# A change to a kernel

A Trainium2 kernel in raw Bass. Each change is traced through the code before it is run; then its result is given, and at the end why.

## The inputs

From the reference program:

~~~python
kernel_name = 'mk_adj_preln_d2_adj_r2_b6f35d'
~~~

The reference program's inputs, by name, type and shape:

~~~text
x: float32 [16, 512, 384]
adj: bool [16, 512, 512]
L0_gnn_W: float32 [12, 384, 32]
L0_gnn_b: float32 [32]
L0_gnn_w_src: float32 [12, 32, 1]
L0_gnn_w_dst: float32 [12, 32, 1]
L0_gnn_H_w: float32 [384, 384]
L0_gnn_H_b: float32 [384]
L1_gnn_Wq: float32 [384, 384]
L1_gnn_bq: float32 [384]
L1_gnn_Wk: float32 [384, 384]
L1_gnn_bk: float32 [384]
L1_gnn_Wv: float32 [384, 384]
L1_gnn_bv: float32 [384]
L1_gnn_Wf: float32 [384, 384]
L1_gnn_bf: float32 [384]
~~~

## The kernel

This version passes the check below. Parts that the changes do not touch are left out, as marked.

~~~python
from contextlib import ExitStack
import concourse.bass as bass
from concourse import mybir
F32, F32R, BF16, U8 = mybir.dt.float32, mybir.dt.float32r, mybir.dt.bfloat16, mybir.dt.uint8
ALU = mybir.AluOpType
ACT = mybir.ActivationFunctionType
AX_X = mybir.AxisListType.X
P = 128
NBATCH, N, D = 16, 512, 384
NT = N // P
KT = D // P
GH, GE = 12, 32
PAIRS = GH // 2
AH, AE = 6, 64
APAIRS = AH // 2
EPS = 1e-5
SLOPE = 0.2
# ... lines 18 to 21 left out
        self.parity = c % 2
# ... lines 23 to 29 left out
        self.sem, self.per_batch = sem, per_batch
        self.credit = 2 * per_batch
    def done(self, batch, n):
        return batch.j * (2 * self.per_batch) + ((batch.c + 2) * self.per_batch + n)
# ... lines 34 to 37 left out
    def sem(self, batch):
        return self.sems[batch.parity]
    def done(self, batch):
        return batch.half() * (16 * self.count) + 32 * self.count
# ... lines 42 to 52 left out
def graph_phase(nc, x, adj, w, b, w_src, w_dst, h_w, h_b, x1):
    with ExitStack() as ctx:
        def sb(name, shape, dt=F32):
            return ctx.enter_context(nc.sbuf_tensor("g_" + name, shape, dt))
        def sem(name):
            return ctx.enter_context(nc.semaphore("g_" + name))
        def steps(name, per_batch):
            return Steps(sem(name), per_batch)
        ident = sb("ident", [P, P])
        identb = sb("identb", [P, P], BF16)
        w_hi, w_lo = sb("w_hi", [P, KT, D], F32R), sb("w_lo", [P, KT, D], F32R)
        hw_hi, hw_lo = sb("hw_hi", [P, KT, D], F32R), sb("hw_lo", [P, KT, D], F32R)
        wsd = sb("wsd", [P, KT, P])
        select = sb("select", [P, GH, P], F32R)
        ones_r = sb("ones_r", [P, P], F32R)
        hb_rows = sb("hb_rows", [P, D], F32R)
        hb32 = sb("hb32", [P, D])
        bias1 = sb("bias1", [P, D])
        minus_half = sb("minus_half", [P, NT])
        xin = [sb(f"xin{i}", [P, NT, D]) for i in range(2)]
        xh = [sb(f"xh{i}", [P, NT, D]) for i in range(2)]
        adj8 = [sb(f"adj8_{i}", [P, NT, N], U8) for i in range(2)]
        adjb = sb("adjb", [P, NT, N], BF16)
        adjT = [sb(f"adjT{i}", [P, NT, N], BF16) for i in range(2)]
        deg = sb("deg", [P, NT])
        lone = [sb(f"lone{i}", [P, NT]) for i in range(2)]
        stats = sb("stats", [P, NT, 6])
# ... lines 80 to 86 stand in the diff
        th = sb("th", [P, NT, D])
        hs = sb("hs", [P, NT, D])
        gate = [sb(f"gate{i}", [P, NT, D]) for i in range(2)]
        thT = sb("thT", [P, KT, N])
        ext = sb("ext", [P, 8])
        s_clip = sb("s_clip", [P, N])
        g_row = sb("g_row", [P, N])
        g_rows = [sb(f"g_rows{i}", [P, N], F32R) for i in range(2)]
        qb_rows = sb("qb_rows", [P, N])
        qb = [sb(f"qb{i}", [P, NT, 44]) for i in range(2)]
        h2 = [sb(f"h2_{i}", [P, NT, GH, GE + 1]) for i in range(2)]
        hmean = [sb(f"hmean{i}", [P, D]) for i in range(2)]
# ... lines 99 to 106 left out
        feat = [sb(f"feat{i}", [P, NT, D]) for i in range(2)]
        ex = sb("ex", [P, NT, D])
# ... lines 109 to 111 left out
        ps_f = [ctx.enter_context(nc.psum_tensor(f"g_ps_f{i}", [P, 512], F32)) for i in range(3)]
        weights_in, consts_in = sem("weights_in"), sem("consts_in")
# ... lines 114 to 120 stand in the diff
        adj_cast = steps("adj_cast", NT)
        stat_done = steps("stat_done", NT)
        mv_done = steps("mv_done", NT)
        var_eps = steps("var_eps", 1)
        rstd_done = steps("rstd_done", 1)
        shift_done = steps("shift_done", 1)
        h0_done = steps("h0_done", NT)
        xh_done = steps("xh_done", 1)
        hT_ready = steps("hT_ready", KT)
        hi_done = steps("hi_done", KT)
        lo_done = steps("lo_done", KT)
        adjT_ready = steps("adjT_ready", NT)
        adjT_done = steps("adjT_done", NT)
# ... lines 134 to 136 left out
        h_ready = steps("h_ready", NT)
        th_done = steps("th_done", NT)
        hs_done = steps("hs_done", NT)
        z_ready = steps("z_ready", NT)
# ... lines 141 to 146 stand in the diff
        ext_done = steps("ext_done", 7)
        clip_done = steps("clip_done", 1)
        qbrow_done = steps("qbrow_done", 2)
        grow_done = steps("grow_done", 1)
        ghi_done = steps("ghi_done", 1)
        glo_done = steps("glo_done", 1)
        qbT_ready = steps("qbT_ready", 1)
        qb_done = steps("qb_done", 1)
        h2_done = steps("h2_done", 2)
        g_ready = steps("g_ready", GH)
        g_done = steps("g_done", GH)
        prob_done = steps("prob_done", GH * NT)
        prob_used = steps("prob_used", GH * NT)
        oT_done = steps("oT_done", PAIRS)
        out_ready = steps("out_ready", PAIRS)
        dn_done = steps("dn_done", PAIRS)
# ... lines 163 to 179 stand in the diff
        place = {use[0]: n for n, use in enumerate(front_uses)}
        def bank(name, i=0):
            return ps_f[place[(name, i)] % 3]
        def wait_bank(pe, batch, name, i=0):
            n = place[(name, i)] - 3
            for done, count in front_uses[n % len(front_uses)][1:]:
                pe.wait_ge(done.sem, done.done(batch, count if n >= 0 else count - done.per_batch))
# ... lines 187 to 189 left out
        def _(sp):
# ... lines 191 to 195 left out
            def load(batch):
                p = batch.parity
                sp.wait_ge(adj_cast.sem, adj_cast.done(batch, -NT))
                sp.sem_inc(alone_sp, 1)
                sp.dma_start(adj8[p][:, :, :], adj[batch.index, :, :].rearrange("(t p) m -> p t m", p=P)
                             ).then_inc(adj_in.sem(batch), 16)
                sp.wait_ge(h0_done.sem, h0_done.done(batch, -NT))
                sp.sem_inc(alone_sp, 1)
                sp.wait_ge(xh_done.sem, xh_done.done(batch, -1))
                sp.sem_inc(alone_sp, 1)
# ... lines 206 to 212 stand in the diff
            def slot(att, front, tail):
                if front is not None:
                    load(front)
                if tail is not None:
                    store(tail)
            run_slots(sp, slot)
            for c in (NBATCH - 2, NBATCH - 1):
                sp.wait_ge(x1_out.sem(Batch(0, c)), x1_out.done(Batch(0, c)))
# ... lines 221 to 227 stand in the diff
            pool.memset(wsd[:, :, :], 0.0).then_inc(const_made, 1)
            pool.memset(hb32[:, :], 0.0).then_inc(const_made, 1)
            pool.wait_ge(const_made, 4)
            pool.affine_select(out=ident[:, :], in_=ident[:, :], compare_op=ALU.not_equal, fill=1.0,
                               base=0, pattern=[[-1, P]], channel_multiplier=1).then_inc(const_made, 1)
            pool.affine_select(out=self32[:, :, :], in_=self32[:, :, :], compare_op=ALU.not_equal, fill=1.0,
                               base=0, pattern=[[-1, GH], [0, P]], channel_multiplier=1).then_inc(const_made, 1)
# ... lines 235 to 239 left out
            for r in range(4):
                for src, at in ((w_src, 0), (w_dst, 32), (w_dst, 64)):
                    cols = flat[GE * r:GE * (r + 1), r + at:r + at + 2 * (P + 4) + 1:P + 4]
                    pool.dma_start(cols, src.rearrange("(q r) e o -> r e (q o)", r=4)[r, :, :],
                                   allow_slow_non_contiguous=True).then_inc(consts_in, 16)
            pool.dma_start(hb32[0:1, :], h_b.rearrange("(o n) -> o n", o=1)).then_inc(consts_in, 16)
            pool.dma_start(hb32[32:33, :], h_b.rearrange("(o n) -> o n", o=1)).then_inc(consts_in, 16)
            pool.dma_start(bias1[:, :].rearrange("p (a e) -> p a e", a=GH),
# ... lines 248 to 270 stand in the diff
            act.activation(hw_hi[:, :, :], stage[:, 1], ACT.Identity).then_inc(const_hi, 1)
            act.wait_ge(const_made, 8)
            act.activation(select[:, :, :], self32[:, :, :], ACT.Identity).then_inc(const_hi, 1)
            act.activation(identb[:, :], ident[:, :], ACT.Identity).then_inc(const_hi, 1)
            def front_cast(f):
                p = f.parity
                act.wait_ge(adj_in.sem(f), adj_in.done(f))
                act.wait_ge(adjT_ready.sem, adjT_ready.done(f, 0))
                act.wait_ge(lone_done.sem, lone_done.done(f, 0))
                for t in range(NT):
# ... lines 281 to 294 stand in the diff
                act.wait_ge(cshi_done.sem, cshi_done.done(f, 0))
                for k in range(KT):
# ... lines 297 to 330 stand in the diff
                act.wait_ge(ext_done.sem, ext_done.done(f, 7))
                act.wait_ge(qbT_ready.sem, qbT_ready.done(f, 0))
                act.activation(qb_rows[32:32 + GH, :], rows[32:32 + GH, :], ACT.Exp,
                               bias=ext[32:32 + GH, 2:3], scale=SLOPE - 1.0).then_inc(qbrow_done.sem, 1)
                act.activation(qb_rows[64:64 + GH, :], rows[64:64 + GH, :], ACT.Exp,
                               bias=ext[64:64 + GH, 3:4]).then_inc(qbrow_done.sem, 1)
                act.wait_ge(clip_done.sem, clip_done.done(f, 1))
                act.wait_ge(glo_done.sem, glo_done.done(f, 0))
# ... lines 339 to 345 stand in the diff
                act.activation(g_all[:, h % 4], ps_g[h % 2][:, :], ACT.Copy).then_inc(g_done.sem, 1)
            def slot(att, f, tail):
                if att is not None:
                    spread(att, 0)
                    spread(att, 1)
                for pr in range(PAIRS):
# ... lines 352 to 371 stand in the diff
            for s in (hT_ready, adjT_ready, h_ready, z_ready, hm_ready, thT_ready, rows_ready, qbT_ready,
                      g_ready, prob_used, out_ready):
                pe.sem_inc(s.sem, s.credit)
# ... lines 375 to 378 left out
            def split_product(out, pairs, bias=None):
                terms = []
                for a_hi, a_lo, b_hi, b_lo in pairs:
                    terms += [(a_hi, b_hi), (a_hi, b_lo), (a_lo, b_hi)]
                if bias is not None:
                    terms.append(bias)
                for n, (lhs, rhs) in enumerate(terms):
                    mm = pe.matmul(out, lhs, rhs, start=n == 0, stop=n == len(terms) - 1)
                return mm
            def front_transpose(f):
                for k in range(KT):
                    wait_bank(pe, f, "hT", k)
# ... lines 391 to 398 stand in the diff
                    pe.wait_ge(adj_cast.sem, adj_cast.done(f, NT))
                    for t in range(NT):
# ... lines 401 to 418 stand in the diff
                split_product(bank("hm")[:, 0:D], [(cs_hi[:, k], cs_lo[:, k], w_hi[:, k], w_lo[:, k])
                                                   for k in range(KT)]).then_inc(hm_ready.sem, 1)
            def front_thT(f):
                for k in range(KT):
                    wait_bank(pe, f, "thT", k)
                    for t in range(NT):
                        pe.wait_ge(th_done.sem, th_done.done(f, t + 1))
                        mm = pe.transpose(bank("thT", k)[:, t * P:(t + 1) * P], th[:, t, k * P:(k + 1) * P],
                                          ident[:, :])
                    mm.then_inc(thT_ready.sem, 1)
            def front_rows(f):
                wait_bank(pe, f, "rows")
                pe.wait_ge(thT_done.sem, thT_done.done(f, KT))
                for k in range(KT):
                    mm = pe.matmul(bank("rows")[:, :], wsd[:, k], thT[:, k], start=k == 0, stop=k == KT - 1)
                mm.then_inc(rows_ready.sem, 1)
            def front_qbT(f):
                wait_bank(pe, f, "qbT")
                pe.wait_ge(qbrow_done.sem, qbrow_done.done(f, 2))
                for t in range(NT):
# ... lines 439 to 445 stand in the diff
                    pe.wait_ge(glo_done.sem, glo_done.done(b, 1))
                pe.wait_ge(g_done.sem, g_done.done(b, h - 1))
                pe.matmul(ps_g[h % 2][:, :], select[:, h], g_rows[b.parity][:, :], start=True, stop=True
                          ).then_inc(g_ready.sem, 1)
            def turn(b, pr):
                pe.wait_ge(oT_done.sem, oT_done.done(b, pr + 1))
                pe.wait_ge(feat_done.sem, feat_done.done(b, pr))
                for t in range(NT):
                    mm = pe.transpose(ps_t[:, t], oT[pr % 2][:, t * P:(t + 1) * P], ident[:, :])
                mm.then_inc(out_ready.sem, 1)
            def slot(att, f, tail):
# ... lines 457 to 459 left out
                for pr in range(PAIRS):
                    if att is not None:
# ... lines 462 to 464 left out
                        if pr == 0:
                            pe.wait_ge(h2_done.sem, h2_done.done(att, 2))
                        pe.wait_ge(oT_done.sem, oT_done.done(att, pr - 1))
                        for m in range(NT):
                            for a in range(2):
                                h = 2 * pr + a
                                n = 8 * pr + 2 * m + a
                                pe.wait_ge(prob_done.sem, prob_done.done(att, n + 1))
# ... lines 473 to 488 stand in the diff
            dve.memset(g_rows[1][:, :].bitcast(F32), 0.0).then_inc(const_lo, 1)
            dve.memset(ps_o[0][:, :], 0.0).then_inc(const_lo, 1)
            dve.memset(ps_o[1][:, :], 0.0).then_inc(const_lo, 1)
            dve.memset(ones_r[:, :].bitcast(F32), 1.0).then_inc(const_lo, 1)
            dve.wait_ge(const_hi, 4)
            dve.tensor_tensor(w_lo[:, :, :], stage[:, 0], w_hi[:, :, :], ALU.subtract).then_inc(const_lo, 1)
            dve.tensor_tensor(hw_lo[:, :, :], stage[:, 1], hw_hi[:, :, :], ALU.subtract).then_inc(const_lo, 1)
# ... lines 496 to 503 left out
            def front_norm(f):
                p = f.parity
                dve.wait_ge(x_in.sem(f), x_in.done(f))
                for t in range(NT):
                    dve.bn_stats(stats[:, t], xin[p][:, t]).then_inc(stat_done.sem, 1)
                dve.wait_ge(rstd_done.sem, rstd_done.done(f, 0))
                dve.wait_ge(shift_done.sem, shift_done.done(f, 0))
                for t in range(NT):
                    dve.wait_ge(stat_done.sem, stat_done.done(f, t + 1))
                    dve.sem_inc(alone_dve, 1)
# ... lines 514 to 519 stand in the diff
                                         op0=ALU.mult, op1=ALU.mult).then_inc(shift_done.sem, 1)
            def front_transposed(f):
                dve.wait_ge(z_ready.sem, z_ready.done(f, 0))
                for k in range(KT):
# ... lines 524 to 529 stand in the diff
                                  ).then_inc(lone_done.sem, 1)
                dve.wait_ge(cshi_done.sem, cshi_done.done(f, 1))
                dve.scalar_tensor_tensor(out=cs_lo[:, :, :],
                                         in0=colsum[:, :].unsqueeze(2).broadcast_to([P, KT, P]),
                                         scalar=1.0 / N, in1=cs_hi[:, :, :], op0=ALU.mult, op1=ALU.subtract
                                         ).then_inc(cslo_done.sem, 1)
            def front_rows(f):
                rows = bank("rows")
# ... lines 538 to 554 left out
                dve.tensor_scalar(s_clip[0:GH, :], rows[0:GH, :], ext[0:GH, 4:5], ext[0:GH, 5:6],
                                  ALU.max, ALU.min).then_inc(clip_done.sem, 1)
            def front_split_g(f):
                p = f.parity
                dve.wait_ge(grow_done.sem, grow_done.done(f, 1))
                dve.wait_ge(g_ready.sem, g_ready.done(f, -GH))
                dve.tensor_copy(g_rows[p][0:GH, :], g_row[0:GH, :]).then_inc(ghi_done.sem, 1)
# ... lines 562 to 589 stand in the diff
                        dve.wait_ge(prob_used.sem, prob_used.done(b, n - 7))
                        dve.scalar_tensor_tensor(out=prob[:, n % 8], in0=g_all[:, h % 4],
                                                 scalar=qb[p][:, m, h:h + 1], in1=adjT[p][:, m],
                                                 op0=ALU.max, op1=ALU.mult).then_inc(prob_done.sem, 1)
            def normalise(b, pr):
                p = b.parity
# ... lines 596 to 603 left out
                dve.wait_ge(feat_done.sem, feat_done.done(b, pr))
                dve.reciprocal(rdn[:, :, :], dn[:, :, :]).then_inc(rdn_done.sem, 1)
                dve.wait_ge(rdn_done.sem, rdn_done.done(b, pr + 1))
                out = feat[p][:, :, 64 * pr:64 * (pr + 1)].rearrange("p t (a e) -> p t a e", a=2)
                src = ps_t[:, :, :].rearrange("p t (a c) -> p t a c", a=2)[:, :, :, 0:GE]
                dve.tensor_tensor(out, src, rdn[:, :, :].unsqueeze(3).broadcast_to([P, NT, 2, GE]),
                                  ALU.mult).then_inc(feat_done.sem, 1)
            def tail_sum(b):
# ... lines 612 to 654 stand in the diff
        def sb(name, shape, dt=F32):
            return ctx.enter_context(nc.sbuf_tensor("a_" + name, shape, dt))
        def sem(name):
            return ctx.enter_context(nc.semaphore("a_" + name))
        def steps(name, per_batch):
            return Steps(sem(name), per_batch)
        ident = sb("ident", [P, P])
        w_hi = [sb(f"w_hi{i}", [P, KT, D], F32R) for i in range(4)]
        w_lo = [sb(f"w_lo{i}", [P, KT, D], F32R) for i in range(4)]
        b_cols = sb("b_cols", [P, 3, KT])
        bf_rows = sb("bf_rows", [P, D], F32R)
        ones_r = sb("ones_r", [P, P], F32R)
        select = sb("select", [P, P], F32R)
        minus_half = sb("minus_half", [P, NT])
# ... lines 669 to 672 left out
        mv = sb("mv", [P, NT, 2])
        rstd = sb("rstd", [P, NT])
        shift = sb("shift", [P, NT])
        hT_hi, hT_lo = sb("hT_hi", [P, KT, N], F32R), sb("hT_lo", [P, KT, N], F32R)
# ... lines 677 to 708 left out
        alone_sp, alone_dve, alone_pool = sem("alone_sp"), sem("alone_dve"), sem("alone_pool")
# ... lines 710 to 717 left out
        var_eps = steps("var_eps", 1)
        rstd_done = steps("rstd_done", 1)
        shift_done = steps("shift_done", 1)
        h1_done = steps("h1_done", NT)
        hT_ready = steps("hT_ready", KT)
# ... lines 723 to 736 left out
        rdn_done = steps("rdn_done", APAIRS)
# ... lines 738 to 754 left out
        def bank(name, i):
            return ps_f[place[(name, i)] % 2]
        def wait_bank(pe, batch, name, i):
            n = place[(name, i)]
            last = n - 2 if n >= 2 else max(m for m in range(len(front_uses)) if m % 2 == n)
            for done, count in front_uses[last][1:]:
                pe.wait_ge(done.sem, done.done(batch, count if n >= 2 else count - done.per_batch))
# ... lines 762 to 807 left out
            def slot(att, f, tail):
                if tail is not None:
                    load_residual(tail)
                if f is not None:
                    load(f)
                    for g in range(APAIRS - 1):
                        place_pair(f, g)
                if tail is not None:
                    store(tail)
                if f is not None:
                    place_pair(f, APAIRS - 1)
# ... lines 819 to 842 left out
            def slot(att, f, tail):
                if f is not None:
                    pool.wait_ge(var_eps.sem, var_eps.done(f, 1))
                    pool.wait_ge(h1_done.sem, h1_done.done(f, 0))
                    pool.wait_ge(shift_done.sem, shift_done.done(f, 0))
                    pool.tensor_tensor(rstd[:, :], mv[:, :, 1], minus_half[:, :], ALU.pow
                                       ).then_inc(rstd_done.sem, 1)
                    pool.wait_ge(adj_in.sem, adj_in.done(f, 16))
                    pool.wait_ge(max_done.sem, max_done.done(f, -AH * NT))
                    pool.sem_inc(alone_pool, 1)
                    pool.tensor_scalar(mask[f.parity][:, :, :], adj8[:, :, :], -NEG, NEG, ALU.mult, ALU.add
                                       ).then_inc(mask_done.sem, 1)
# ... lines 855 to 867 left out
            def front_norm(f):
                act.wait_ge(shift_done.sem, shift_done.done(f, 1))
                act.wait_ge(x_in.sem, x_in.done(f, 16))
                for t in range(NT):
                    act.activation(h1[:, t], h1[:, t], ACT.Relu, bias=shift[:, t:t + 1],
                                   scale=rstd[:, t:t + 1]).then_inc(h1_done.sem, 1)
# ... lines 874 to 946 left out
            def split_product(out, pairs, bias=None):
                terms = []
                for a_hi, a_lo, b_hi, b_lo in pairs:
                    terms += [(a_hi, b_hi), (a_hi, b_lo), (a_lo, b_hi)]
                if bias is not None:
                    terms.append(bias)
                for n, (lhs, rhs) in enumerate(terms):
                    mm = pe.matmul(out, lhs, rhs, start=n == 0, stop=n == len(terms) - 1)
                return mm
# ... lines 956 to 1070 left out
            def front_norm(f):
                dve.wait_ge(x_in.sem, x_in.done(f, 16))
                for t in range(NT):
                    dve.bn_stats(stats[:, t], h1[:, t]).then_inc(stat_done.sem, 1)
                dve.wait_ge(rstd_done.sem, rstd_done.done(f, 0))
                dve.wait_ge(shift_done.sem, shift_done.done(f, 0))
                for t in range(NT):
                    dve.wait_ge(stat_done.sem, stat_done.done(f, t + 1))
                    dve.sem_inc(alone_dve, 1)
                    dve.bn_aggr(mv[:, t], stats[:, t]).then_inc(mv_done.sem, 1)
                dve.wait_ge(mv_done.sem, mv_done.done(f, NT))
                dve.tensor_scalar(mv[:, :, 1], mv[:, :, 1], EPS, None, ALU.add).then_inc(var_eps.sem, 1)
                dve.wait_ge(rstd_done.sem, rstd_done.done(f, 1))
                dve.wait_ge(h1_done.sem, h1_done.done(f, 0))
                dve.scalar_tensor_tensor(out=shift[:, :], in0=mv[:, :, 0], scalar=-1.0, in1=rstd[:, :],
                                         op0=ALU.mult, op1=ALU.mult).then_inc(shift_done.sem, 1)
# ... lines 1087 to 1189 left out
~~~

## The check

Each version is built for the chip and then run in the instruction-level simulator with its race detector on. The run must end, and the outputs must be finite and agree with the reference within bounds. A version can fail by a data race, a semaphore race, a deadlock, NaN or inf, wrong values, a read of memory that it has not written, or a refusal by the build. The simulator fills memory that was never written with NaN and refuses most reads of bytes that still belong to an earlier tile. The race detector takes semaphore waits and drains, with what follows from them, as order. Queue order serves between TensorE's matmuls and transposes, except in the row-tile case below; on another engine it does not order a compute instruction's write after an earlier compute instruction's read, whatever the distance. It also counts as data races, when nothing orders them, two engines on one PSUM bank and 32-partition quadrant, reads included; two matmuls from different row tiles of one tiling mode into one bank and quadrant; and two Pool instructions in which different Q7 cores both read or both write the same 16 partitions, the cores being counted from each operand's start partition. A wait on an engine's compute instruction covers its earlier compute instructions. Most reads of SBUF or PSUM bytes last written under another tensor's name are refused, padding included.

## Change 1, to the kernel above

~~~diff
--- before.py
+++ after.py
@@ -80,7 +80,7 @@
         mv = sb("mv", [P, NT, 2])
         rstd = sb("rstd", [P, NT])
         shift = sb("shift", [P, NT])
-        h0 = [sb(f"h0_{i}", [P, NT, D]) for i in range(2)]
+        h0 = sb("h0", [P, NT, D])
         hT_hi, hT_lo = sb("hT_hi", [P, KT, N], F32R), sb("hT_lo", [P, KT, N], F32R)
         colsum = sb("colsum", [P, KT])
         cs_hi, cs_lo = sb("cs_hi", [P, KT, P], F32R), sb("cs_lo", [P, KT, P], F32R)
@@ -114,7 +114,7 @@
         const_made = sem("const_made")
         const_hi = sem("const_hi")
         const_lo = sem("const_lo")
-        alone_sp, alone_dve = sem("alone_sp"), sem("alone_dve")
+        alone_sp, alone_dve, alone_pool = sem("alone_sp"), sem("alone_dve"), sem("alone_pool")
         x_in = Transfers([sem("x_in0"), sem("x_in1")])
         adj_in = Transfers([sem("adj_in0"), sem("adj_in1")])
         x1_out = Transfers([sem("x1_out0"), sem("x1_out1")])
@@ -141,6 +141,9 @@
         gate_done = steps("gate_done", NT)
         hm_ready = steps("hm_ready", 1)
         hm_done = steps("hm_done", 1)
+        blend_done = steps("blend_done", 3)
+        hs_biased = steps("hs_biased", 1)
+        hm_biased = steps("hm_biased", 1)
         thT_ready = steps("thT_ready", KT)
         thT_done = steps("thT_done", KT)
         rows_ready = steps("rows_ready", 1)
@@ -163,17 +166,17 @@
         rdn_done = steps("rdn_done", PAIRS)
         feat_done = steps("feat_done", PAIRS)
         mean_added = steps("mean_added", NT)
-        bias_added = steps("bias_added", 1)
         ex_done = steps("ex_done", 1)
-        mix_done = steps("mix_done", 4)
+        mix_done = steps("mix_done", 2)
+        x1_done = steps("x1_done", 1)
         front_uses = (
             [(("hT", k), (hi_done, k + 1), (lo_done, k + 1)) for k in range(KT)]
+            + [(("h", t), (th_done, t + 1), (hs_done, t + 1)) for t in range(NT)]
+            + [(("thT", k), (thT_done, k + 1)) for k in range(KT)]
+            + [(("z", t), (gate_done, t + 1)) for t in range(NT)]
+            + [(("rows", 0), (clip_done, 1), (qbrow_done, 2))]
+            + [(("hm", 0), (hm_done, 1))]
             + [(("adjT", t), (adjT_done, t + 1)) for t in range(NT)]
-            + [(("h", t), (th_done, t + 1), (hs_done, t + 1)) for t in range(NT)]
-            + [(("z", t), (gate_done, t + 1)) for t in range(NT)]
-            + [(("hm", 0), (hm_done, 1))]
-            + [(("thT", k), (thT_done, k + 1)) for k in range(KT)]
-            + [(("rows", 0), (clip_done, 1), (qbrow_done, 2))]
             + [(("qbT", 0), (qb_done, 1))]
         )
         assert len(front_uses) % 3 == 0
@@ -206,7 +209,7 @@
                 sp.dma_start(xin[p][:, :, :], x[batch.index, :, :].rearrange("(t p) d -> p t d", p=P)
                              ).then_inc(x_in.sem(batch), 16)
             def store(batch):
-                sp.wait_ge(mix_done.sem, mix_done.done(batch, 4))
+                sp.wait_ge(x1_done.sem, x1_done.done(batch, 1))
                 sp.sem_inc(alone_sp, 1)
                 sp.dma_start(x1[batch.index, :, :].rearrange("(t p) d -> p t d", p=P),
                              feat[batch.parity][:, :, :]).then_inc(x1_out.sem(batch), 16)
@@ -221,7 +224,7 @@
                 sp.sem_inc(alone_sp, 1)
         @block.gpsimd
         def _(pool):
-            for s in (rstd_done, xh_done):
+            for s in (rstd_done, xh_done, blend_done, hs_biased, hm_biased, h2_done, x1_done):
                 pool.sem_inc(s.sem, s.credit)
             pool.memset(ident[:, :], 0.0).then_inc(const_made, 1)
             pool.memset(self32[:, :, :], 0.0).then_inc(const_made, 1)
@@ -248,23 +251,65 @@
                            b.rearrange("(o a e) -> o a e", o=1, a=1).broadcast_to([P, GH, GE])
                            ).then_inc(consts_in, 16)
             pool.wait_ge(const_made, 8)
-            def slot(att, front, tail):
-                if front is not None:
-                    pool.wait_ge(var_eps.sem, var_eps.done(front, 1))
-                    pool.wait_ge(h0_done.sem, h0_done.done(front, 0))
-                    pool.wait_ge(shift_done.sem, shift_done.done(front, 0))
-                    pool.tensor_tensor(rstd[:, :], mv[:, :, 1], minus_half[:, :], ALU.pow
-                                       ).then_inc(rstd_done.sem, 1)
-                    pool.wait_ge(h0_done.sem, h0_done.done(front, NT))
-                    pool.wait_ge(mix_done.sem, mix_done.done(front, -4))
-                    p = front.parity
-                    pool.tensor_tensor(xh[p][:, :, :], xin[p][:, :, :], h0[p][:, :, :], ALU.add
-                                       ).then_inc(xh_done.sem, 1)
+            def front_residual(f):
+                p = f.parity
+                pool.wait_ge(var_eps.sem, var_eps.done(f, 1))
+                pool.wait_ge(h0_done.sem, h0_done.done(f, 0))
+                pool.wait_ge(shift_done.sem, shift_done.done(f, 0))
+                pool.tensor_tensor(rstd[:, :], mv[:, :, 1], minus_half[:, :], ALU.pow
+                                   ).then_inc(rstd_done.sem, 1)
+                pool.wait_ge(h0_done.sem, h0_done.done(f, NT))
+                pool.wait_ge(x1_done.sem, x1_done.done(f, -1))
+                pool.tensor_tensor(xh[p][:, :, :], xin[p][:, :, :], h0[:, :, :], ALU.add
+                                   ).then_inc(xh_done.sem, 1)
+                pool.wait_ge(hs_done.sem, hs_done.done(f, NT))
+                pool.tensor_tensor(hs[:, :, :], hs[:, :, :], bias1[:, :].unsqueeze(1).broadcast_to([P, NT, D]),
+                                   ALU.add).then_inc(hs_biased.sem, 1)
+            def front_blend(f):
+                p = f.parity
+                pool.wait_ge(gate_done.sem, gate_done.done(f, NT))
+                pool.sem_inc(alone_pool, 1)
+                pool.tensor_scalar(gate[p][:, :, :], gate[p][:, :, :], 0.5, 0.5, ALU.mult, ALU.add
+                                   ).then_inc(blend_done.sem, 1)
+                pool.wait_ge(blend_done.sem, blend_done.done(f, 1))
+                pool.wait_ge(hT_ready.sem, hT_ready.done(f, KT))
+                pool.wait_ge(xh_done.sem, xh_done.done(f, 1))
+                pool.tensor_tensor(h0[:, :, :], h0[:, :, :], gate[p][:, :, :], ALU.mult
+                                   ).then_inc(blend_done.sem, 1)
+                pool.wait_ge(blend_done.sem, blend_done.done(f, 2))
+                pool.tensor_tensor(xh[p][:, :, :], xh[p][:, :, :], h0[:, :, :], ALU.subtract
+                                   ).then_inc(blend_done.sem, 1)
+                pool.wait_ge(hm_done.sem, hm_done.done(f, 1))
+                pool.tensor_tensor(hmean[p][:, :], hmean[p][:, :], bias1[:, :], ALU.add
+                                   ).then_inc(hm_biased.sem, 1)
+            def front_h2(f):
+                p = f.parity
+                pool.wait_ge(hs_biased.sem, hs_biased.done(f, 1))
+                pool.wait_ge(qb_done.sem, qb_done.done(f, 1))
+                pool.wait_ge(prob_used.sem, prob_used.done(f, -GH * NT))
+                pool.tensor_tensor(h2[p][:, :, :, 0:GE],
+                                   hs[:, :, :].rearrange("p t (h e) -> p t h e", h=GH),
+                                   qb[p][:, :, 32:32 + GH].unsqueeze(3).broadcast_to([P, NT, GH, GE]),
+                                   ALU.mult).then_inc(h2_done.sem, 1)
+                pool.tensor_copy(h2[p][:, :, :, GE], qb[p][:, :, 32:32 + GH]).then_inc(h2_done.sem, 1)
+            def tail_add(b):
+                pool.wait_ge(mix_done.sem, mix_done.done(b, 2))
+                pool.wait_ge(blend_done.sem, blend_done.done(b, 3))
+                pool.tensor_tensor(feat[b.parity][:, :, :], feat[b.parity][:, :, :], xh[b.parity][:, :, :],
+                                   ALU.add).then_inc(x1_done.sem, 1)
+            def slot(att, f, tail):
+                if f is not None:
+                    front_residual(f)
+                if tail is not None:
+                    tail_add(tail)
+                if f is not None:
+                    front_blend(f)
+                    front_h2(f)
             run_slots(pool, slot)
         @block.scalar
         def _(act):
             for s in (adj_cast, h0_done, hi_done, adjT_done, cshi_done, th_done, hs_done, gate_done,
-                      hm_done, thT_done, qbrow_done, grow_done, g_done, oT_done, ex_done):
+                      hm_done, thT_done, qbrow_done, grow_done, qb_done, g_done, oT_done, ex_done):
                 act.sem_inc(s.sem, s.credit)
             act.wait_ge(weights_in, 32)
             act.activation(w_hi[:, :, :], stage[:, 0], ACT.Identity).then_inc(const_hi, 1)
@@ -281,14 +326,12 @@
                     act.activation(adjb[:, t], adj8[p][:, t], ACT.Copy, accum_out=deg[:, t:t + 1]
                                    ).then_inc(adj_cast.sem, 1)
             def front_norm(f):
-                p = f.parity
                 act.wait_ge(shift_done.sem, shift_done.done(f, 1))
-                act.wait_ge(mix_done.sem, mix_done.done(f, -4))
-                for t in range(NT):
-                    act.activation(h0[p][:, t], xin[p][:, t], ACT.Relu, bias=shift[:, t:t + 1],
+                act.wait_ge(blend_done.sem, blend_done.done(f, 0))
+                for t in range(NT):
+                    act.activation(h0[:, t], xin[f.parity][:, t], ACT.Relu, bias=shift[:, t:t + 1],
                                    scale=rstd[:, t:t + 1]).then_inc(h0_done.sem, 1)
             def front_transposed(f):
-                p = f.parity
                 act.wait_ge(z_ready.sem, z_ready.done(f, 0))
                 act.wait_ge(lo_done.sem, lo_done.done(f, 0))
                 act.wait_ge(cslo_done.sem, cslo_done.done(f, 0))
@@ -297,34 +340,38 @@
                     act.wait_ge(hT_ready.sem, hT_ready.done(f, k + 1))
                     act.activation(hT_hi[:, k], bank("hT", k)[:, :], ACT.Identity,
                                    accum_out=colsum[:, k:k + 1]).then_inc(hi_done.sem, 1)
-                act.wait_ge(prob_done.sem, prob_done.done(f, -GH * NT))
-                for t in range(NT):
-                    act.wait_ge(adjT_ready.sem, adjT_ready.done(f, t + 1))
-                    act.activation(adjT[p][:, t], bank("adjT", t)[:, 0:N // 2].bitcast(BF16), ACT.Copy
-                                   ).then_inc(adjT_done.sem, 1)
+            def front_colsum(f):
                 act.wait_ge(hi_done.sem, hi_done.done(f, KT))
                 act.wait_ge(hm_ready.sem, hm_ready.done(f, 0))
                 act.activation(cs_hi[:, :, :], colsum[:, :].unsqueeze(2).broadcast_to([P, KT, P]),
                                ACT.Identity, scale=1.0 / N).then_inc(cshi_done.sem, 1)
-            def front_linear(f):
-                p = f.parity
+            def front_h(f):
                 act.wait_ge(thT_ready.sem, thT_ready.done(f, 0))
                 act.wait_ge(h2_done.sem, h2_done.done(f, 0))
                 for t in range(NT):
                     act.wait_ge(h_ready.sem, h_ready.done(f, t + 1))
                     act.activation(th[:, t], bank("h", t)[:, 0:D], ACT.Tanh).then_inc(th_done.sem, 1)
                     act.activation(hs[:, t], bank("h", t)[:, 0:D], ACT.Copy).then_inc(hs_done.sem, 1)
-                for t in range(NT):
-                    act.wait_ge(z_ready.sem, z_ready.done(f, t + 1))
-                    act.activation(gate[p][:, t], bank("z", t)[:, 0:D], ACT.Tanh, scale=0.5
-                                   ).then_inc(gate_done.sem, 1)
-                act.wait_ge(hm_ready.sem, hm_ready.done(f, 1))
-                act.activation(hmean[p][:, :], bank("hm")[:, 0:D], ACT.Copy).then_inc(hm_done.sem, 1)
             def front_thT(f):
                 act.wait_ge(rows_ready.sem, rows_ready.done(f, 0))
                 for k in range(KT):
                     act.wait_ge(thT_ready.sem, thT_ready.done(f, k + 1))
                     act.activation(thT[:, k], bank("thT", k)[:, :], ACT.Copy).then_inc(thT_done.sem, 1)
+            def front_z(f):
+                act.wait_ge(x1_done.sem, x1_done.done(f, -1))
+                for t in range(NT):
+                    act.wait_ge(z_ready.sem, z_ready.done(f, t + 1))
+                    act.activation(gate[f.parity][:, t], bank("z", t)[:, 0:D], ACT.Tanh, scale=0.5
+                                   ).then_inc(gate_done.sem, 1)
+            def front_mean(f):
+                act.wait_ge(hm_ready.sem, hm_ready.done(f, 1))
+                act.activation(hmean[f.parity][:, :], bank("hm")[:, 0:D], ACT.Copy).then_inc(hm_done.sem, 1)
+            def front_adjT(f):
+                act.wait_ge(prob_done.sem, prob_done.done(f, -GH * NT))
+                for t in range(NT):
+                    act.wait_ge(adjT_ready.sem, adjT_ready.done(f, t + 1))
+                    act.activation(adjT[f.parity][:, t], bank("adjT", t)[:, 0:N // 2].bitcast(BF16), ACT.Copy
+                                   ).then_inc(adjT_done.sem, 1)
             def front_rows(f):
                 rows = bank("rows")
                 act.wait_ge(rows_ready.sem, rows_ready.done(f, 1))
@@ -339,7 +386,20 @@
                 act.wait_ge(ghi_done.sem, ghi_done.done(f, 0))
                 act.activation(g_row[0:GH, :], s_clip[0:GH, :], ACT.Exp, bias=ext[0:GH, 6:7],
                                scale=1.0 - SLOPE).then_inc(grow_done.sem, 1)
-            front = [front_norm, front_transposed, front_linear, front_thT, front_rows]
+            def front_qb(f):
+                act.wait_ge(qbT_ready.sem, qbT_ready.done(f, 1))
+                act.wait_ge(prob_done.sem, prob_done.done(f, -GH * NT))
+                act.wait_ge(h2_done.sem, h2_done.done(f, -2))
+                turned = bank("qbT")[:, :].rearrange("p (t c) -> p t c", t=NT)
+                act.activation(qb[f.parity][:, :, :], turned[:, :, 32:76], ACT.Copy).then_inc(qb_done.sem, 1)
+            def tail_exp(b):
+                act.wait_ge(mean_added.sem, mean_added.done(b, NT))
+                act.wait_ge(mix_done.sem, mix_done.done(b, 0))
+                act.activation(ex[:, :, :], feat[b.parity][:, :, :], ACT.Exp, bias=-1.0
+                               ).then_inc(ex_done.sem, 1)
+            front_before = [[front_norm], [], [front_cast, front_colsum], [], [front_rows], []]
+            front_after = [[front_transposed], [front_h], [front_thT, front_z], [front_mean, front_adjT],
+                           [front_qb], []]
             def spread(b, h):
                 act.wait_ge(g_ready.sem, g_ready.done(b, h + 1))
                 act.wait_ge(prob_done.sem, prob_done.done(b, 8 * (h // 2 - 1)))
@@ -352,20 +412,19 @@
                     if att is not None and pr + 1 < PAIRS:
                         spread(att, 2 * pr + 2)
                         spread(att, 2 * pr + 3)
-                    if f is not None and pr == 0:
-                        front_cast(f)
-                    if tail is not None and pr == 0:
-                        act.wait_ge(bias_added.sem, bias_added.done(tail, 1))
-                        act.wait_ge(mix_done.sem, mix_done.done(tail, 0))
-                        act.activation(ex[:, :, :], feat[tail.parity][:, :, :], ACT.Exp, bias=-1.0
-                                       ).then_inc(ex_done.sem, 1)
-                    if f is not None and pr < len(front):
-                        front[pr](f)
+                    if tail is not None and pr == 2:
+                        tail_exp(tail)
+                    if f is not None:
+                        for step in front_before[pr]:
+                            step(f)
                     if att is not None:
                         act.wait_ge(prob_used.sem, prob_used.done(att, 8 * (pr + 1)))
                         act.wait_ge(out_ready.sem, out_ready.done(att, pr - 1))
                         act.activation(oT[pr % 2][:, :], ps_o[pr % 2][:, :], ACT.Copy
                                        ).then_inc(oT_done.sem, 1)
+                    if f is not None:
+                        for step in front_after[pr]:
+                            step(f)
             run_slots(act, slot)
         @block.tensor
         def _(pe):
@@ -391,8 +450,9 @@
                     for t in range(NT):
                         pe.wait_ge(h0_done.sem, h0_done.done(f, t + 1))
                         mm = pe.transpose(bank("hT", k)[:, t * P:(t + 1) * P],
-                                          h0[f.parity][:, t, k * P:(k + 1) * P], ident[:, :])
+                                          h0[:, t, k * P:(k + 1) * P], ident[:, :])
                     mm.then_inc(hT_ready.sem, 1)
+            def front_adjT(f):
                 for m in range(NT):
                     wait_bank(pe, f, "adjT", m)
                     out = bank("adjT", m)[:, 0:N // 2].bitcast(BF16)
@@ -401,18 +461,22 @@
                         mm = pe.transpose(out[:, t * P:(t + 1) * P], adjb[:, t, m * P:(m + 1) * P],
                                           identb[:, :])
                     mm.then_inc(adjT_ready.sem, 1)
-            def front_linear(f):
+            def front_linear(f, name, r_hi, r_lo, ready):
                 pe.wait_ge(hi_done.sem, hi_done.done(f, KT))
                 pe.wait_ge(lo_done.sem, lo_done.done(f, KT))
-                for name, r_hi, r_lo, ready in (("h", w_hi, w_lo, h_ready), ("z", hw_hi, hw_lo, z_ready)):
-                    for t in range(NT):
-                        wait_bank(pe, f, name, t)
-                        cols = slice(t * P, (t + 1) * P)
-                        split_product(bank(name, t)[:, 0:D],
-                                      [(hT_hi[:, k, cols], hT_lo[:, k, cols], r_hi[:, k], r_lo[:, k])
-                                       for k in range(KT)],
-                                      bias=(ones_r[:, :], hb_rows[:, :]) if name == "z" else None,
-                                      ).then_inc(ready.sem, 1)
+                for t in range(NT):
+                    wait_bank(pe, f, name, t)
+                    cols = slice(t * P, (t + 1) * P)
+                    split_product(bank(name, t)[:, 0:D],
+                                  [(hT_hi[:, k, cols], hT_lo[:, k, cols], r_hi[:, k], r_lo[:, k])
+                                   for k in range(KT)],
+                                  bias=(ones_r[:, :], hb_rows[:, :]) if name == "z" else None,
+                                  ).then_inc(ready.sem, 1)
+            def front_h(f):
+                front_linear(f, "h", w_hi, w_lo, h_ready)
+            def front_z(f):
+                front_linear(f, "z", hw_hi, hw_lo, z_ready)
+            def front_mean(f):
                 pe.wait_ge(cshi_done.sem, cshi_done.done(f, 1))
                 pe.wait_ge(cslo_done.sem, cslo_done.done(f, 1))
                 wait_bank(pe, f, "hm")
@@ -439,7 +503,8 @@
                     mm = pe.transpose(bank("qbT")[:, t * P:(t + 1) * P], qb_rows[:, t * P:(t + 1) * P],
                                       ident[:, :])
                 mm.then_inc(qbT_ready.sem, 1)
-            front = [None, front_transpose, front_linear, front_thT, front_rows, front_qbT]
+            front = [[front_transpose], [front_h], [front_thT, front_z], [front_rows, front_mean, front_adjT],
+                     [front_qbT], []]
             def spread(b, h):
                 if h == 0:
                     pe.wait_ge(ghi_done.sem, ghi_done.done(b, 1))
@@ -473,16 +538,17 @@
                                 pe.matmul(ps_o[pr % 2][64 * a:64 * a + GE + 1, :],
                                           h2[att.parity][:, m, h], prob[:, n % 8],
                                           start=m == 0, stop=m == NT - 1).then_inc(prob_used.sem, 1)
-                    if f is not None and front[pr] is not None:
-                        front[pr](f)
+                    if f is not None:
+                        for step in front[pr]:
+                            step(f)
                     if att is not None:
                         turn(att, pr)
             run_slots(pe, slot)
         @block.vector
         def _(dve):
             for s in (stat_done, mv_done, var_eps, shift_done, lo_done, lone_done, cslo_done, ext_done,
-                      clip_done, ghi_done, glo_done, qb_done, h2_done, prob_done, dn_done, rdn_done,
-                      feat_done, mean_added, bias_added, mix_done):
+                      clip_done, ghi_done, glo_done, prob_done, dn_done, rdn_done, feat_done, mean_added,
+                      mix_done):
                 dve.sem_inc(s.sem, s.credit)
             dve.memset(qb_rows[:, :], 0.0).then_inc(const_lo, 1)
             dve.memset(g_rows[0][:, :].bitcast(F32), 0.0).then_inc(const_lo, 1)
@@ -514,6 +580,7 @@
                     dve.bn_aggr(mv[:, t], stats[:, t]).then_inc(mv_done.sem, 1)
                 dve.wait_ge(mv_done.sem, mv_done.done(f, NT))
                 dve.tensor_scalar(mv[:, :, 1], mv[:, :, 1], EPS, None, ALU.add).then_inc(var_eps.sem, 1)
+            def front_shift(f):
                 dve.wait_ge(rstd_done.sem, rstd_done.done(f, 1))
                 dve.wait_ge(h0_done.sem, h0_done.done(f, 0))
                 dve.scalar_tensor_tensor(out=shift[:, :], in0=mv[:, :, 0], scalar=-1.0, in1=rstd[:, :],
@@ -524,6 +591,7 @@
                     dve.wait_ge(hi_done.sem, hi_done.done(f, k + 1))
                     dve.tensor_tensor(hT_lo[:, k], bank("hT", k)[:, :], hT_hi[:, k], ALU.subtract
                                       ).then_inc(lo_done.sem, 1)
+            def front_colsum(f):
                 dve.wait_ge(adj_cast.sem, adj_cast.done(f, NT))
                 dve.wait_ge(mean_added.sem, mean_added.done(f, -NT))
                 dve.tensor_scalar(lone[f.parity][:, :], deg[:, :], 0.0, None, ALU.is_equal
@@ -562,28 +630,14 @@
                 dve.wait_ge(ghi_done.sem, ghi_done.done(f, 1))
                 dve.tensor_tensor(g_rows[p][32:32 + GH, :], g_row[0:GH, :], g_rows[p][0:GH, :],
                                   ALU.subtract).then_inc(glo_done.sem, 1)
-            def front_h2(f):
-                p = f.parity
-                front_split_g(f)
-                dve.wait_ge(qbT_ready.sem, qbT_ready.done(f, 1))
-                turned = bank("qbT")[:, :].rearrange("p (t c) -> p t c", t=NT)
-                dve.tensor_copy(qb[p][:, :, :], turned[:, :, 32:76]).then_inc(qb_done.sem, 1)
-                dve.wait_ge(qb_done.sem, qb_done.done(f, 1))
-                dve.wait_ge(hs_done.sem, hs_done.done(f, NT))
-                dve.wait_ge(prob_used.sem, prob_used.done(f, -GH * NT))
-                dve.tensor_tensor(h2[p][:, :, :, 0:GE],
-                                  hs[:, :, :].rearrange("p t (h e) -> p t h e", h=GH),
-                                  qb[p][:, :, 32:32 + GH].unsqueeze(3).broadcast_to([P, NT, GH, GE]),
-                                  ALU.mult).then_inc(h2_done.sem, 1)
-                dve.tensor_copy(h2[p][:, :, :, GE], qb[p][:, :, 32:32 + GH]).then_inc(h2_done.sem, 1)
-            front = [front_norm, front_transposed, None, None, front_rows, front_h2]
-            def probabilities(b, pr):
+            def probabilities(b, pr, part):
                 p = b.parity
-                dve.wait_ge(g_done.sem, g_done.done(b, 2 * pr + 2))
-                if pr == 0:
+                if part == 0:
+                    dve.wait_ge(g_done.sem, g_done.done(b, 2 * pr + 2))
+                if pr == 0 and part == 0:
                     dve.wait_ge(adjT_done.sem, adjT_done.done(b, NT))
                     dve.wait_ge(qb_done.sem, qb_done.done(b, 1))
-                for m in range(NT):
+                for m in range(2 * part, 2 * part + 2):
                     for a in range(2):
                         h = 2 * pr + a
                         n = 8 * pr + 2 * m + a
@@ -612,43 +666,38 @@
                 p = b.parity
                 y = feat[p]
                 dve.wait_ge(feat_done.sem, feat_done.done(b, PAIRS))
-                dve.wait_ge(hm_done.sem, hm_done.done(b, 1))
+                dve.wait_ge(hm_biased.sem, hm_biased.done(b, 1))
                 for t in range(NT):
                     dve.scalar_tensor_tensor(out=y[:, t], in0=hmean[p][:, :], scalar=lone[p][:, t:t + 1],
                                              in1=y[:, t], op0=ALU.mult, op1=ALU.add
                                              ).then_inc(mean_added.sem, 1)
-                dve.wait_ge(mean_added.sem, mean_added.done(b, NT))
-                dve.tensor_tensor(y[:, :, :], y[:, :, :], bias1[:, :].unsqueeze(1).broadcast_to([P, NT, D]),
-                                  ALU.add).then_inc(bias_added.sem, 1)
             def tail_mix(b):
-                p = b.parity
-                y = feat[p]
-                def mix(n, **kw):
-                    dve.wait_ge(mix_done.sem, mix_done.done(b, n))
-                    dve.scalar_tensor_tensor(**kw).then_inc(mix_done.sem, 1)
+                y = feat[b.parity]
                 dve.wait_ge(ex_done.sem, ex_done.done(b, 1))
-                mix(0, out=y[:, :, :], in0=ex[:, :, :], scalar=1.0, in1=y[:, :, :], op0=ALU.min, op1=ALU.max)
-                mix(1, out=y[:, :, :], in0=y[:, :, :], scalar=-1.0, in1=h0[p][:, :, :],
-                    op0=ALU.add, op1=ALU.subtract)
-                dve.wait_ge(gate_done.sem, gate_done.done(b, NT))
-                mix(2, out=y[:, :, :], in0=gate[p][:, :, :], scalar=1.0, in1=y[:, :, :],
-                    op0=ALU.add, op1=ALU.mult)
-                dve.wait_ge(xh_done.sem, xh_done.done(b, 1))
-                mix(3, out=y[:, :, :], in0=y[:, :, :], scalar=0.5, in1=xh[p][:, :, :],
-                    op0=ALU.mult, op1=ALU.add)
+                dve.scalar_tensor_tensor(out=y[:, :, :], in0=ex[:, :, :], scalar=1.0, in1=y[:, :, :],
+                                         op0=ALU.min, op1=ALU.max).then_inc(mix_done.sem, 1)
+                dve.wait_ge(mix_done.sem, mix_done.done(b, 1))
+                dve.wait_ge(blend_done.sem, blend_done.done(b, 1))
+                dve.scalar_tensor_tensor(out=y[:, :, :], in0=y[:, :, :], scalar=-1.0,
+                                         in1=gate[b.parity][:, :, :], op0=ALU.add, op1=ALU.mult
+                                         ).then_inc(mix_done.sem, 1)
+            front = [[front_norm, front_shift, None], [None, front_transposed, None], [None, None, None],
+                     [None, None, front_colsum], [None, front_rows, None], [None, front_split_g, None]]
             def slot(att, f, tail):
                 for pr in range(PAIRS):
-                    if att is not None:
-                        probabilities(att, pr)
+                    for part in range(3):
+                        if f is not None and front[pr][part] is not None:
+                            front[pr][part](f)
+                        if part < 2 and att is not None:
+                            probabilities(att, pr, part)
                     if pr == 0 and tail is not None:
                         normalise(tail, PAIRS - 1)
-                        tail_sum(tail)
-                    if pr == 1 and tail is not None:
-                        tail_mix(tail)
                     if pr > 0 and att is not None:
                         normalise(att, pr - 1)
-                    if f is not None and front[pr] is not None:
-                        front[pr](f)
+                    if pr == 1 and tail is not None:
+                        tail_sum(tail)
+                    if pr == 2 and tail is not None:
+                        tail_mix(tail)
             run_slots(dve, slot)
 def dense_phase(nc, x1, adj, w_q, b_q, w_k, b_k, w_v, b_v, w_f, b_f, out):
     with ExitStack() as ctx:
~~~

### Trace

**Step 1. The hunks in order.**
- `h0` becomes one buffer. `alone_pool` is added.
- New Steps: `blend_done` (3), `hs_biased` (1), `hm_biased` (1), `x1_done` (1). `mix_done` falls to 2 and `bias_added` goes.
- `front_uses` is reordered to hT, h, thT, z, rows, hm, adjT, qbT over three PSUM banks.
- SP `store` waits on `x1_done`.
- Pool gains the hs bias, the gate blend, the hmean bias, h2 and the final add.
- ACT: `h0` single, `front_transposed` and `front_linear` split up, `front_qb` and `tail_exp` added, steps listed in `front_before` and `front_after`.
- PE: the front steps are split and reordered.
- DVE: h2, qb and the bias add removed, `probabilities` split into parts, the tail mix cut to two operations, the `front` table rewritten.

**Step 2. Which batches share a slot.** `run_slots` is left out, so the distance between `f`, `att` and `tail` has to come from printed lines. ACT's former `front_transposed`, run at pr 1, waited `prob_done.done(f, -GH * NT)`, all 48 probabilities of batch f-2. If att were f-2 in that slot, ACT would stall before later spreads, so that passing order forces att to be newer than f-2. It cannot be f itself, because `spread(att, 0)` opens the ACT slot before any front step. So att = f-1. DVE's `normalise(att, 0)` waits `feat_done.done(b, 0)`, all of batch att-1, whose last pair comes from `normalise(tail, PAIRS - 1)` at pr 0. So tail = f-2.

**Step 3. h0, one buffer.** ACT `front_norm` overwrites it after `blend_done.done(f, 0)`, all three blends of f-1. The second blend waited for `hT_ready` (PE's reads), and `xh_done` covers the Pool add. The third blend is the last reader. The single buffer is ordered.

**Step 4. hs, gate and qb.** ACT rewrites `hs` after `h2_done.done(f, 0)`. The Pool bias add waits for `hs_done.done(f, NT)`, and the h2 product waits for `hs_biased`. `gate[p]` is rewritten after `x1_done.done(f, -1)`, which follows both mixes of f-2. ACT writes `qb[p]` after `prob_done` and `h2_done` of f-2. Orders hold. Pool touches no PSUM: `qb` leaves `ps_f` through ACT, as the PSUM page of the Trainium skill requires of GpSimd.

**Step 5. bias1, now read by Pool.** Its DMA increments `consts_in`, yet no printed Pool line waits on `consts_in` before the hs add. Order could come through `hs_done`, the PE matmuls and a constant wait, but the opening waits of PE and DVE are left out. This stays open.

**Step 6. Bank places.** KT = 3 and NT = 4. hT takes places 0-2, h 3-6, thT 7-9, z 10-13, rows 14, hm 15, adjT 16-19, qbT 20. That is 21 uses, so the modulo-3 assertion holds. PE issues transpose, h, thT, z, rows, mean, adjT, qbT, which is the same order.

**Step 7. Do the bank releases agree with ACT's order?** `wait_bank` waits for the use three places earlier:
- adjT 0 (place 16) waits for place 13, z 3: `gate_done` 4, given by ACT at pr 2.
- adjT 1 (place 17) waits for place 14, rows: `(clip_done, 1), (qbrow_done, 2)`.
- adjT 2 waits for hm, and adjT 3 for adjT 0.

On ACT the pr 3 entry of `front_after` is `[front_mean, front_adjT]`, while `front_rows`, the only place that increments `qbrow_done` after the credit, is in `front_before[4]`.

Batch 0, slot 0, in numbers. `qbrow_done` has two per batch and credit 4. PE in `front_adjT` at m = 1 waits for (0+2)*2 + 2 = 6, while the semaphore holds 4. `clip_done` needs 3 and holds 2; DVE can supply it in `front_rows` at pr 4, given `ext_done`.

ACT at pr 3 copies hm, then adjT 0, then runs `act.wait_ge(adjT_ready.sem, adjT_ready.done(f, t + 1))` with t = 1: it needs 8 + 2 = 10. PE has raised `adjT_ready` to 9, for m = 0 only.

So ACT waits for PE's second adjT transpose, and PE waits for ACT's two `qbrow_done` increments, which come later in ACT's own stream. Each engine has its own instruction stream in program order, so neither wait can be passed. In the old list adjT stood at places 3-6 and was copied long before rows, so the cycle comes with this reorder.

**Step 8. Could anything break the cycle?** A larger `credit` would have to reach 6, but it is `2 * per_batch` = 4. The bank number does not help either: 17 % 3 and 14 % 3 are both 2. With att None in slot 0 the attention lines drop out, and both lists still run at pr 3 and pr 4. The cycle stands on every schedule.

**Step 9. Does ACT get that far in slot 0?** `front_norm` needs `shift_done`, which DVE gives in `front_shift` after Pool's `rstd`. `front_z` needs `x1_done.done(f, -1)` = 1, against a credit of 2. `front_mean` needs hm, whose bank needs z 2, and `cslo_done`, which DVE gives at pr 3 in `front_colsum` after ACT's pr 2 `front_cast` and `front_colsum`. All are reachable.

**Step 10. Pool's own order, for later slots.** `front_residual(f)` waits `x1_done.done(f, -1)`, which is 3 for batch 2. The credit is 2 and the only increment is in `tail_add`. In the slot where f = 2 and tail = 0, `front_residual(f)` comes before `tail_add(tail)` on the same Pool queue. Pool would be waiting for an instruction behind its own wait. This is a second, independent deadlock, two slots later.

**Step 11. Remaining places.** DVE's `tail_mix` waits for `ex_done` and for `blend_done.done(b, 1)`, the gate scaling it reads. `tail_sum` waits for `hm_biased`. Each closes on its own wait.

**Step 12. Weighing.** The first certain fault is the ACT-PE cycle at adjT 1 of the first batch, with Pool's wait on itself behind it. The `bias1` order rests on unseen lines and is only possible. The forecast is a run that stops with engines waiting on each other.

Verdict before the run: it deadlocks (chance of passing: 2 in 100).

### Result

The version deadlocked.

~~~text
DeadlockException: Deadlock detected!
simulate(): machine quiescent with 8 timeline(s) still parked — deadlock:
  Core 0: ACT waits for PE, PE waits for ACT.
  The program has branches, so an instruction said to be still to come may never run.
  Core 0: ACT is stuck at I-445 (Activation, kernel.py:373): g_adjT_ready (Sem125) is 9 and must be >= 10. PE I-1309 (Matmult, kernel.py:461) would add 1, but comes 4 instructions after I-1305, where PE is stuck; 14 more instructions would add to it.
  Core 0: PE is stuck at I-1305 (EventSemaphore, just before kernel.py:461): g_qbrow_done (Sem145) is 4 and must be >= 6. ACT I-453 (Activation, kernel.py:380) would add 1, but comes 4 instructions after I-445, where ACT is stuck; 7 more instructions would add to it.
  Core 0: SP is stuck at I-106 (EventSemaphore, just before kernel.py:214): g_x1_done (Sem164) is 2 and must be >= 3. PL I-280 (TensorTensor, kernel.py:298) would add 1, but comes 29 instructions after I-214, where PL is stuck; 3 more instructions would add to it.
  Core 0: PL is stuck at I-214 (EventSemaphore, just before kernel.py:290): g_qb_done (Sem150) is 2 and must be >= 3. ACT I-462 (Activation, kernel.py:394) would add 1, but comes 9 instructions after I-445, where ACT is stuck; 3 more instructions would add to it.
  Core 0: DVE is stuck at I-2997 (EventSemaphore, just before kernel.py:629): g_grow_done (Sem146) is 2 and must be >= 3. ACT I-458 (Activation, kernel.py:387) would add 1, but comes 7 instruction
~~~

## Trying a fix

Step 7 found it: ACT's 9 against 10 on `g_adjT_ready` and PE's 4 against 6 on `g_qbrow_done` are its adjT 1 cycle. SP, PL and the DVE line, which is cut, queue behind ACT. Step 10's wait for `x1_done` ahead of `tail_add` is mended too.

~~~diff
--- before.py
+++ after.py
@@ -252,6 +252,5 @@
                            ).then_inc(consts_in, 16)
             pool.wait_ge(const_made, 8)
-            def front_residual(f):
-                p = f.parity
+            def front_rstd(f):
                 pool.wait_ge(var_eps.sem, var_eps.done(f, 1))
                 pool.wait_ge(h0_done.sem, h0_done.done(f, 0))
@@ -259,4 +258,6 @@
                 pool.tensor_tensor(rstd[:, :], mv[:, :, 1], minus_half[:, :], ALU.pow
                                    ).then_inc(rstd_done.sem, 1)
+            def front_residual(f):
+                p = f.parity
                 pool.wait_ge(h0_done.sem, h0_done.done(f, NT))
                 pool.wait_ge(x1_done.sem, x1_done.done(f, -1))
@@ -300,8 +301,9 @@
             def slot(att, f, tail):
                 if f is not None:
-                    front_residual(f)
+                    front_rstd(f)
                 if tail is not None:
                     tail_add(tail)
                 if f is not None:
+                    front_residual(f)
                     front_blend(f)
                     front_h2(f)
@@ -399,6 +401,6 @@
                                ).then_inc(ex_done.sem, 1)
             front_before = [[front_norm], [], [front_cast, front_colsum], [], [front_rows], []]
-            front_after = [[front_transposed], [front_h], [front_thT, front_z], [front_mean, front_adjT],
-                           [front_qb], []]
+            front_after = [[front_transposed], [front_h], [front_thT, front_z], [front_mean],
+                           [front_adjT, front_qb], []]
             def spread(b, h):
                 act.wait_ge(g_ready.sem, g_ready.done(b, h + 1))
@@ -504,6 +506,6 @@
                                       ident[:, :])
                 mm.then_inc(qbT_ready.sem, 1)
-            front = [[front_transpose], [front_h], [front_thT, front_z], [front_rows, front_mean, front_adjT],
-                     [front_qbT], []]
+            front = [[front_transpose], [front_h], [front_thT, front_z], [front_rows, front_mean],
+                     [front_adjT, front_qbT], []]
             def spread(b, h):
                 if h == 0:
~~~

ACT now issues `front_rows` before it copies adjT, and PE leaves pr 3 before it needs `qbrow_done`, so the pr 4 spreads are not caught behind that wait. Pool gives `rstd`, adds the tail, then rewrites `xh`. Bank order and all counts stay. The main risks are the left-out PE spread lines, likely ahead of the pr 4 matmuls, and the `bias1` order of step 5, which rests on unseen waits. A pass is more likely than not. Chance of passing: 80 in 100.

The patched version passed the check.

The run confirms that both waits now close and that the left-out spread lines and `bias1` order brought no fault in the simulator; the patched version was not run on a chip. The patch cures the fault and keeps the new bank order. It gives up adjT work at pr 3, now at pr 4, and puts the `hs` bias behind `tail_add` too. No run tested the Pool hunks alone, nor ACT's move of `front_adjT` without PE's; that the later slots need PE's move rests on the left-out spread lines.

## Why change 1 failed

The deciding rule comes from the code: two waits on two engines deadlock when each awaited increment stands behind the other engine's wait. Before the change adjT followed hT in `front_uses`, and ACT copied it at pr 1, long before `front_rows`.

A second rule covers Pool: a wait must not stand ahead of the only instruction in its own queue that can satisfy it. Before the change that wait was on `mix_done`, which DVE raised.

A chip would hang too, since the overview page of the Trainium skill gives each engine its own instruction stream, synchronised only through semaphores.

The trace in hindsight. The forecast was right. Step 7 decided it, and the message confirms its values. Step 2's slot distance rested on the left-out `run_slots` and was inferred from printed waits; no run shown tests it directly.

Step 10's second fault was not reached by the failing run. The patched version does not have it: that wait still stands in `front_residual`, which now comes after `tail_add`, with the `rstd` work split off ahead of both. Step 5's doubt about `bias1` is eased: the patched version keeps the same `hs` add and raised no race in the simulator; the ordering lines stay unseen.

To carry over. When the order of uses of rotating PSUM banks is changed, recompute which earlier use each place waits for, and check that the release does not stand behind any wait, on its own engine or through another, that needs the new use.
